# Reordered key/query transfers on the DMA queue, with matching reordering of the overlapped recurrence step on the vector, scalar and tensor engines

A Trainium2 kernel in raw Bass, reviewed for correctness before it was run.

## The reference

~~~python
import numpy as np
import jax
import jax.numpy as jnp
def _softmax(x, axis=-1):
    return jax.nn.softmax(x, axis=axis)
def _gelu(x):
    return jax.nn.gelu(x, approximate=True)
def _silu(x):
    return jax.nn.silu(x)
def _sigmoid(x):
    return jax.nn.sigmoid(x)
def _layernorm(x, axis=-1, eps=1e-05):
    m = jnp.mean(x, axis=axis, keepdims=True)
    v = jnp.var(x, axis=axis, keepdims=True)
    return (x - m) / jnp.sqrt(v + eps)
def _scatter_add(tgt, idx, src, axis=0):
    return tgt.at[idx].add(src)
def _segment_sum(src, seg, n):
    return jax.ops.segment_sum(src, seg, n)
kernel_name = 'mk_macaron_d1_jaxref_r8_473f1d'
def setup_inputs(seed: int=0):
    np.random.seed(seed)
    _w = jnp.asarray
    def _L0_attn_setup():
        import jax, jax.numpy as jnp
        import numpy as np
        B, T, D, H, K, V, F = (4, 512, 128, 8, 128, 128, 512)
        EPS = 1e-05
        def layernorm(x, w, b):
            m = jnp.mean(x, -1, keepdims=True)
            v = jnp.var(x, -1, keepdims=True)
            return (x - m) * jax.lax.rsqrt(v + EPS) * w + b
        def l2norm(x):
            return x * jax.lax.rsqrt(jnp.sum(x * x, -1, keepdims=True) + 1e-06)
        def gdn_recurrence(q, k, v, alpha, beta):
            qT = jnp.moveaxis(q, 1, 0)
            kT = jnp.moveaxis(k, 1, 0)
            vT = jnp.moveaxis(v, 1, 0)
            aT = jnp.moveaxis(alpha, 1, 0)
            bT = jnp.moveaxis(beta, 1, 0)
            def step(S, inp):
                q_t, k_t, v_t, a_t, b_t = inp
                kS = jnp.einsum('bhk,bhkv->bhv', k_t, S)
                bk = (b_t[..., None] * k_t)[..., :, None]
                S = a_t[..., None, None] * (S - bk * kS[..., None, :]) + bk * v_t[..., None, :]
                o = jnp.einsum('bhk,bhkv->bhv', q_t, S)
                return (S, o)
            S0 = jnp.zeros((q.shape[0], H, K, V), q.dtype)
            _, oT = jax.lax.scan(step, S0, (qT, kT, vT, aT, bT))
            return jnp.moveaxis(oT, 0, 1)
        key = jax.random.key(seed)
        ks = jax.random.split(key, 12)
        s = 0.02
        return {'x': jax.random.normal(ks[0], (B, T, D), jnp.float32), 'Wq': jax.random.normal(ks[1], (D, H * K), jnp.float32) * s, 'Wk': jax.random.normal(ks[2], (D, H * K), jnp.float32) * s, 'Wv': jax.random.normal(ks[3], (D, H * V), jnp.float32) * s, 'Wb': jax.random.normal(ks[4], (D, H), jnp.float32) * s, 'Wa': jax.random.normal(ks[5], (D, H), jnp.float32) * s, 'Wo': jax.random.normal(ks[6], (H * V, D), jnp.float32) * s, 'ln1_w': jnp.ones((D,), jnp.float32), 'ln1_b': jnp.zeros((D,), jnp.float32), 'ln2_w': jnp.ones((D,), jnp.float32), 'ln2_b': jnp.zeros((D,), jnp.float32), 'W1': jax.random.normal(ks[7], (D, F), jnp.float32) * s, 'b1': jnp.zeros((F,), jnp.float32), 'W2': jax.random.normal(ks[8], (F, D), jnp.float32) * s, 'b2': jnp.zeros((D,), jnp.float32)}
    _L0_attn_in = _L0_attn_setup()
    def _L0_ffn_setup():
        import jax, jax.numpy as jnp
        import numpy as np
        D_IN, D_HID = (128, 512)
        def _ternary(key, shape):
            return jax.random.randint(key, shape, -1, 2).astype(jnp.float32)
        def _tlin(x, w, s):
            return jnp.einsum('bsi,oi->bso', x, w) * s
        key = jax.random.key(seed)
        ks = jax.random.split(key, 12)
        inv = lambda fan: 1.0 / np.sqrt(fan).astype(np.float32)
        return {'x': jax.random.normal(ks[0], (4, 256, D_IN), dtype=jnp.float32), 'w1_w': _ternary(ks[1], (D_HID, D_IN)), 'w1_s': jax.random.uniform(ks[2], (D_HID,), dtype=jnp.float32) * inv(D_IN), 'w2_w': _ternary(ks[3], (D_HID, D_IN)), 'w2_s': jax.random.uniform(ks[4], (D_HID,), dtype=jnp.float32) * inv(D_IN), 'h1_w': _ternary(ks[5], (D_HID, D_HID)), 'h1_s': jax.random.uniform(ks[6], (D_HID,), dtype=jnp.float32) * inv(D_HID), 'h2_w': _ternary(ks[7], (D_HID, D_HID)), 'h2_s': jax.random.uniform(ks[8], (D_HID,), dtype=jnp.float32) * inv(D_HID), 'w3_w': _ternary(ks[9], (D_IN, D_HID)), 'w3_s': jax.random.uniform(ks[10], (D_IN,), dtype=jnp.float32) * inv(D_HID)}
    _L0_ffn_in = _L0_ffn_setup()
    _d = {'L0_attn_x': _L0_attn_in['x'], 'L0_attn_Wq': _L0_attn_in['Wq'], 'L0_attn_Wk': _L0_attn_in['Wk'], 'L0_attn_Wv': _L0_attn_in['Wv'], 'L0_attn_Wb': _L0_attn_in['Wb'], 'L0_attn_Wa': _L0_attn_in['Wa'], 'L0_attn_Wo': _L0_attn_in['Wo'], 'L0_attn_ln1_w': _L0_attn_in['ln1_w'], 'L0_attn_ln1_b': _L0_attn_in['ln1_b'], 'L0_attn_ln2_w': _L0_attn_in['ln2_w'], 'L0_attn_ln2_b': _L0_attn_in['ln2_b'], 'L0_attn_W1': _L0_attn_in['W1'], 'L0_attn_b1': _L0_attn_in['b1'], 'L0_attn_W2': _L0_attn_in['W2'], 'L0_attn_b2': _L0_attn_in['b2'], 'L0_ffn_w1_w': _L0_ffn_in['w1_w'], 'L0_ffn_w1_s': _L0_ffn_in['w1_s'], 'L0_ffn_w2_w': _L0_ffn_in['w2_w'], 'L0_ffn_w2_s': _L0_ffn_in['w2_s'], 'L0_ffn_h1_w': _L0_ffn_in['h1_w'], 'L0_ffn_h1_s': _L0_ffn_in['h1_s'], 'L0_ffn_h2_w': _L0_ffn_in['h2_w'], 'L0_ffn_h2_s': _L0_ffn_in['h2_s'], 'L0_ffn_w3_w': _L0_ffn_in['w3_w'], 'L0_ffn_w3_s': _L0_ffn_in['w3_s']}
    _x0 = _d['L0_attn_x']
    _d['L0_attn_x'] = jax.random.normal(jax.random.fold_in(jax.random.key(seed), 1), (8, 512, 128), dtype=_x0.dtype)
    del _x0
    return _d
def reference(L0_attn_x, L0_attn_Wq, L0_attn_Wk, L0_attn_Wv, L0_attn_Wb, L0_attn_Wa, L0_attn_Wo, L0_attn_ln1_w, L0_attn_ln1_b, L0_attn_ln2_w, L0_attn_ln2_b, L0_attn_W1, L0_attn_b1, L0_attn_W2, L0_attn_b2, L0_ffn_w1_w, L0_ffn_w1_s, L0_ffn_w2_w, L0_ffn_w2_s, L0_ffn_h1_w, L0_ffn_h1_s, L0_ffn_h2_w, L0_ffn_h2_s, L0_ffn_w3_w, L0_ffn_w3_s):
    def _L0_attn_ref(x, Wq, Wk, Wv, Wb, Wa, Wo, ln1_w, ln1_b, ln2_w, ln2_b, W1, b1, W2, b2):
        import jax, jax.numpy as jnp
        import numpy as np
        B, T, D, H, K, V, F = (4, 512, 128, 8, 128, 128, 512)
        EPS = 1e-05
        def layernorm(x, w, b):
            m = jnp.mean(x, -1, keepdims=True)
            v = jnp.var(x, -1, keepdims=True)
            return (x - m) * jax.lax.rsqrt(v + EPS) * w + b
        def l2norm(x):
            return x * jax.lax.rsqrt(jnp.sum(x * x, -1, keepdims=True) + 1e-06)
        def gdn_recurrence(q, k, v, alpha, beta):
            qT = jnp.moveaxis(q, 1, 0)
            kT = jnp.moveaxis(k, 1, 0)
            vT = jnp.moveaxis(v, 1, 0)
            aT = jnp.moveaxis(alpha, 1, 0)
            bT = jnp.moveaxis(beta, 1, 0)
            def step(S, inp):
                q_t, k_t, v_t, a_t, b_t = inp
                kS = jnp.einsum('bhk,bhkv->bhv', k_t, S)
                bk = (b_t[..., None] * k_t)[..., :, None]
                S = a_t[..., None, None] * (S - bk * kS[..., None, :]) + bk * v_t[..., None, :]
                o = jnp.einsum('bhk,bhkv->bhv', q_t, S)
                return (S, o)
            S0 = jnp.zeros((q.shape[0], H, K, V), q.dtype)
            _, oT = jax.lax.scan(step, S0, (qT, kT, vT, aT, bT))
            return jnp.moveaxis(oT, 0, 1)
        b, t, _ = x.shape
        n = layernorm(x, ln1_w, ln1_b)
        q = l2norm(jax.nn.silu(n @ Wq).reshape(b, t, H, K))
        k = l2norm(jax.nn.silu(n @ Wk).reshape(b, t, H, K))
        v = jax.nn.silu(n @ Wv).reshape(b, t, H, V)
        beta = jax.nn.sigmoid(n @ Wb)
        alpha = jax.nn.sigmoid(n @ Wa)
        o = gdn_recurrence(q, k, v, alpha, beta).reshape(b, t, H * V) @ Wo
        x = x + o
        h = layernorm(x, ln2_w, ln2_b)
        x = x + (jax.nn.gelu(h @ W1 + b1, approximate=False) @ W2 + b2)
        return x
    def _L0_ffn_ref(x, w1_w, w1_s, w2_w, w2_s, h1_w, h1_s, h2_w, h2_s, w3_w, w3_s):
        import jax, jax.numpy as jnp
        import numpy as np
        D_IN, D_HID = (128, 512)
        def _ternary(key, shape):
            return jax.random.randint(key, shape, -1, 2).astype(jnp.float32)
        def _tlin(x, w, s):
            return jnp.einsum('bsi,oi->bso', x, w) * s
        h = jax.nn.silu(_tlin(x, w1_w, w1_s)) * _tlin(x, w2_w, w2_s)
        h = jax.nn.gelu(_tlin(h, h1_w, h1_s), approximate=False)
        h = jax.nn.gelu(_tlin(h, h2_w, h2_s), approximate=False)
        return _tlin(h, w3_w, w3_s)
    x = L0_attn_x
    x = x + 0.5 * _L0_ffn_ref(_layernorm(x, axis=-1), L0_ffn_w1_w, L0_ffn_w1_s, L0_ffn_w2_w, L0_ffn_w2_s, L0_ffn_h1_w, L0_ffn_h1_s, L0_ffn_h2_w, L0_ffn_h2_s, L0_ffn_w3_w, L0_ffn_w3_s)
    x = x + _L0_attn_ref(_layernorm(x, axis=-1), L0_attn_Wq, L0_attn_Wk, L0_attn_Wv, L0_attn_Wb, L0_attn_Wa, L0_attn_Wo, L0_attn_ln1_w, L0_attn_ln1_b, L0_attn_ln2_w, L0_attn_ln2_b, L0_attn_W1, L0_attn_b1, L0_attn_W2, L0_attn_b2)
    x = x + 0.5 * _L0_ffn_ref(_layernorm(x, axis=-1), L0_ffn_w1_w, L0_ffn_w1_s, L0_ffn_w2_w, L0_ffn_w2_s, L0_ffn_h1_w, L0_ffn_h1_s, L0_ffn_h2_w, L0_ffn_h2_s, L0_ffn_w3_w, L0_ffn_w3_s)
    return x
_drawn_inputs = setup_inputs
def setup_inputs(seed=0):
    import zlib
    import numpy as np
    out = dict(_drawn_inputs(seed))
    spreads = {'L0_attn_ln1_w': (1.0, 0.2),
     'L0_attn_ln1_b': (0.0, 0.1),
     'L0_attn_ln2_w': (1.0, 0.2),
     'L0_attn_ln2_b': (0.0, 0.1),
     'L0_attn_b1': (0.0, 0.1),
     'L0_attn_b2': (0.0, 0.1)}
    factors = {}
    for name, (base, spread) in spreads.items():
        noise = np.random.default_rng([zlib.crc32(name.encode()), seed]).standard_normal(out[name].shape)
        drawn = base * np.exp(spread * noise) if base else spread * noise
        out[name] = jnp.asarray(drawn.astype(out[name].dtype))
    for name, factor in factors.items():
        out[name] = (out[name] * factor).astype(out[name].dtype)
    return out
~~~

## The kernel before

This version passed the check below.

Parts that the change does not touch are left out, as marked.

~~~python
from contextlib import ExitStack
import concourse.bass as bass
from concourse import mybir
B, T, D, H, HID = 8, 512, 128, 8, 512
C = 128
NC = T // C
U = NC * H
KB = HID // 128
BS = 32
NBLK = C // BS
EPS_LN, EPS_L2 = 1e-5, 1e-6
NEG = -1e30
RSQRT_STEPS = 11
ALL = range(KB)
FFN_SLOTS = 5 * KB
JOIN_SLOTS = [6, 8, 10, 12, 14, 16, 18]
LATE_SLOTS = [10, 12, 14, 16, 17, 18, 19]
ALONE = ([(c, i) for c in range(NC) for i in (2, 3)] + [(c, i) for c in range(NC) for i in (0, 1)]
         + [(c, i) for c in range(NC) for i in (4, 5)])
STEP_ORDER = (2, 3, 0, 1, 4, 5)
NG = NC + 1
JOIN_BANKS = (6, 7)
def place(b, c, i):
    return ALONE.index((c, i)) if b == 0 else 6 * c + STEP_ORDER.index(i)
def at_end(b, c):
    return (b, c) == (B - 1, NC - 1)
def build_program(nc, d):
    f32, f32r, bf16, i32 = mybir.dt.float32, mybir.dt.float32r, mybir.dt.bfloat16, mybir.dt.int32
    ALU, ACT, AX = mybir.AluOpType, mybir.ActivationFunctionType, mybir.AxisListType
    ctx = ExitStack()
    with ctx:
        def sb(name, shape, dt=f32):
            return ctx.enter_context(nc.sbuf_tensor(name, shape, dt))
        def sem(name):
            return ctx.enter_context(nc.semaphore(name))
# ... lines 36 to 75 left out
        V = sb("V", [128, U, 128])
        KD = sb("KD", [128, U - H, 128])
        KT = sb("KT", [128, U, 128])
        QET = sb("QET", [128, U, 128])
        R = sb("R", [128, U, 128])
        MT = sb("MT", [128, U, 128])
        TB = sb("TB", [128, U, 64])
# ... lines 83 to 114 left out
        bank = [ctx.enter_context(nc.psum_tensor(f"bank{i}", [128, 512], f32)) for i in range(8)]
        def heads(bk):
            return bk[:, :].rearrange("p (h n) -> p h n", h=4)
        def gated(n, b):
# ... lines 119 to 133 left out
        blocks_out = nc.dram_tensor("blocks_out", [NBLK, U, BS, BS], f32).ap()
        t_back = nc.dram_tensor("t_back", [NBLK, U, BS, BS], f32).ap()
        g_rows = nc.dram_tensor("g_rows", [U, C], f32).ap()
        k_rows = nc.dram_tensor("k_rows", [NC, 128, H * 128], f32).ap()
        q_rows = nc.dram_tensor("q_rows", [NC, 128, H * 128], f32).ap()
        e_rows = nc.dram_tensor("e_rows", [U, C], f32).ap()
        r_back = nc.dram_tensor("r_back", [NBLK, U, BS, BS], f32).ap()
# ... lines 141 to 161 left out
        F = {"f1": ffn_sems("f1"), "f2": ffn_sems("f2")}
# ... lines 163 to 198 left out
        STEPS = [(("p32", (0, 0)), ("p32", (1, 0))), (("p32", (0, 1)), ("p32", (1, 1))),
# ... lines 200 to 202 left out
        NS = len(STEPS)
        AHEAD = NS - 2
# ... lines 205 to 220 left out
        def _(sp):
# ... lines 222 to 241 left out
            for dst, src in ((wba[:, 0:H], d["Wb"]), (wba[:, H:], d["Wa"]),
# ... lines 243 to 246 left out
                sp.dma_start(dst, src).then_inc(ld_a, 16)
            def grow_in(b, c):
                if c == 0:
                    sp.wait_ge(g_out, b * 16 + 16)
# ... lines 251 to 254 left out
            def blocks(b, c):
                sp.wait_ge(p_dk, b * 2 * NC + 2 * c + 2)
                for p in range(NBLK):
                    r = slice(BS * p, BS * p + BS)
# ... lines 259 to 265 left out
            def blocks_in(b):
                sp.wait_ge(b_out, b * 256 + 256)
                sp.dma_start(blkA[:, :], blocks_out.rearrange("p u j i -> (p u) (j i)")).then_inc(b_in, 16)
            def k_store(b, c):
                sp.wait_ge(k_turned, (b - 1) * NC + c + 1)
                sp.dma_start(k_rows[c, :, :], R[:, H * c:H * c + H, :].rearrange("p h n -> p (h n)")).then_inc(k_out, 16)
            def k_load(b, c):
# ... lines 273 to 276 left out
                for k in range(NBLK):
                    sp.dma_start(KT[BS * k:BS * k + BS, H * c:H * c + H, :].rearrange("x u (r p) -> x u r p", r=NBLK),
                                 blocked[k]).then_inc(k_in[c % 2], 16)
            def q_store(b, c):
                sp.wait_ge(q_turned, (b - 1) * NC + c + 1)
                sp.dma_start(q_rows[c, :, :], mid[:, :]).then_inc(q_out, 16)
            def q_load(b, c):
                sp.wait_ge(q_out, 16 * ((b - 1) * NC + c + 1))
                blocked = q_rows[c, :, :].rearrange("(r x) (u k p) -> k x u r p", r=NBLK, u=H, k=NBLK)
                for k in range(NBLK):
                    sp.dma_start(QET[BS * k:BS * k + BS, H * c:H * c + H, :].rearrange("x u (r p) -> x u r p", r=NBLK),
                                 blocked[k]).then_inc(q_in[c % 2], 16)
            def e_store(b):
                sp.wait_ge(n_eT, b)
                if b > 1:
                    sp.wait_ge(e_in, 16 * (b - 1) * (NC - 1))
                sp.dma_start(e_rows, eT[:, :]).then_inc(e_out, 16)
            def e_load(b, c):
                if c == 1:
                    sp.wait_ge(e_out, 16 * b)
                    sp.wait_ge(F["f1"]["hid"], KB * min(b + 2, B))
                else:
                    sp.wait_ge(p_qe, b * (NC - 1) + c - 1)
                sp.dma_start(erow, e_rows[H * c:H * c + H, :].rearrange("h i -> (h i)").partition_broadcast(128)
                             ).then_inc(e_in, 16)
            def P(b):
                k_store(b, 0), k_load(b, 0), grow_in(b, 1)
                for c in range(1, NC):
                    blocks(b, c - 1)
                    if not at_end(b, c):
                        k_store(b, c)
                    q_store(b, c - 1)
                    if not at_end(b, c):
                        k_load(b, c)
                    if c == 1:
                        e_store(b)
                    if c < NC - 1:
                        grow_in(b, c + 1)
                    q_load(b, c - 1)
                blocks(b, NC - 1), blocks_in(b)
                q_store(b, NC - 1), q_load(b, NC - 1), e_load(b, 1)
            def P_alone():
                for c in range(NC):
                    blocks(0, c)
                blocks_in(0)
            def scaled_rows(b):
                e_load(b, 2), e_load(b, 3)
            def back(b):
                sp.wait_ge(b_prod, b * 2 * (BS - 1) + 2 * (BS - 1))
                sp.dma_start(t_back.rearrange("p u i c -> (p u) (i c)"), blkT[:, :]).then_inc(b_Tout, 16)
                sp.wait_ge(b_R, b + 1)
                sp.dma_start(r_back.rearrange("p u c i -> (p u) (c i)"), blkA[:, :]).then_inc(b_Rout, 16)
                sp.wait_ge(b_Tout, b * 16 + 16)
                if b == 0:
                    sp.wait_ge(a_TB, 1)
                for p, col in ((0, 0), (2, 0), (1, BS)):
                    sp.dma_start(TB[BS * p:BS * p + BS, :, col:col + BS],
                                 t_back[p, :, :, :].rearrange("u i c -> i u c")).then_inc(b_TB, 16)
                sp.wait_ge(b_Rout, b * 16 + 16)
                for p in range(NBLK):
                    r = slice(BS * p, BS * p + BS)
                    sp.dma_start(R[r, :, r], r_back[p, :, :, :].rearrange("u c i -> c u i")).then_inc(b_Rin, 16)
            def rows(b):
# ... lines 340 to 345 left out
            for c in range(NC):
                gate_rows(MT, c, a_gate[c])
            for c in range(1, NC):
                gate_rows(QET, c, a_rows[c])
            load_xin(2), load_x1(1), P_alone(), back(0), rows(1), grow_in(1, 0)
            for t in range(1, B - 2):
                P(t), load_x1(t + 1), load_xin(t + 2), back(t), scaled_rows(t), rows(t + 1), store(t - 1), grow_in(t + 1, 0)
# ... lines 353 to 356 left out
        def _(pool):
# ... lines 358 to 429 left out
            def M_residual(b):
                pool.wait_ge(s_xa, b * NC + NC)
                pool.wait_ge(x1_moved, b + 1)
                pool.tensor_tensor(x1m[:, :, :], xa[:, :, :], x1m[:, :, :], ALU.add).then_inc(m_xab, 1)
            def M_bias(b):
                pool.wait_ge(m_xab, b + 1)
                pool.tensor_tensor(x1m[:, :, :], x1m[:, :, :],
                                   b2row[:, :].unsqueeze(1).to_broadcast([128, NC, D]), ALU.add).then_inc(m_xab2, 1)
            def SP(s, p):
# ... lines 439 to 445 left out
                if p is not None:
                    norm(p, NC)
                    pool.wait_ge(p_dk, p * 2 * NC + 2 * NC)
                M_bias(s)
                if p is not None:
# ... lines 451 to 460 left out
        def _(dve):
            def rsqrt(done, b, x, y, ta, tb):
# ... lines 463 to 466 left out
                for i in range(3):
# ... lines 468 to 473 left out
                    dve.scalar_tensor_tensor(out=y, in0=tb, scalar=1.5, in1=y, op0=ALU.add, op1=ALU.mult
                                             ).then_inc(done, 1)
            def moments(s, b, x, eps=EPS_LN):
                for c in range(NC):
                    last = dve.bn_stats(s.st[:, c, :], x[:, c, :])
# ... lines 479 to 488 left out
                dve.wait_ge(s.sq, b + 1)
                dve.tensor_tensor(s.ve[:, :], s.ve[:, :], s.ta[:, :], ALU.add).then_inc(s.var, 1)
            def normed(s, b, x, out):
                dve.wait_ge(s.newton, b * RSQRT_STEPS + RSQRT_STEPS)
                for c in range(NC):
                    last = dve.tensor_scalar(out[:, c, :], x[:, c, :], s.mean[:, c:c + 1], s.rs[:, c:c + 1],
                                             ALU.subtract, ALU.mult)
                last.then_inc(s.rows, 1)
            def inverse(s, b):
                dve.wait_ge(s.var, b + 1)
                rsqrt(s.newton, b, s.ve[:, :], s.rs[:, :], s.ta[:, :], s.tb[:, :])
            def layernorm(s, b, x, out):
                moments(s, b, x), inverse(s, b), normed(s, b, x, out)
            def LN_F1(b):
                dve.wait_ge(ld_x, b * 16 + 16)
                layernorm(ln_f["f1"], b, xin, xin)
            def LN_F2(b):
                dve.wait_ge(m_x2, b + 1)
                layernorm(ln_f["f2"], b, x2, xn)
            def LN_M_moments(b):
                dve.wait_ge(s_xa, b * NC + NC)
                moments(ln_m, b, xa), inverse(ln_m, b)
            def LN_M_rows(b):
                dve.wait_ge(m_xab, b + 1)
                normed(ln_m, b, xa, xa)
            def gating(n, b, o):
                f = F[n]
                dve.wait_ge(f["gate"], b * 2 * KB + 2 * o + 2)
                dve.wait_ge(f["silu"], b * KB + o + 1)
                dve.scalar_tensor_tensor(out=gated(n, b)[:, o, :], in0=bank[gate_bank(n, b, o) + 1][:, :], scalar=s2[:, o:o + 1],
                                         in1=gate_out(n, b, o), op0=ALU.mult, op1=ALU.mult).then_inc(f["hid"], 1)
            def result(n, b, x):
                f = F[n]
                dve.wait_ge(f["l4"], b + 1)
                dve.tensor_tensor(xn[:, :, :], heads(bank[4]), s3row[:, :].unsqueeze(1).to_broadcast([128, NC, D]),
                                  ALU.mult).then_inc(f["sc"], 1)
                dve.wait_ge(f["sc"], b + (2 if n == "f2" else 1))
                dve.tensor_tensor(x[:, :, :], xn[:, :, :], x[:, :, :], ALU.add).then_inc(f["res"], 1)
            def F1_result(b):
                dve.wait_ge(ld_x1, b * 16 + 16)
                result("f1", b, x1)
            def N(b):
                N_moments(b), N_newton(b), N_rows(b, xn1, NC, ln_n.rows), N_rows(b, n0, 0, n_n0)
# ... lines 532 to 577 left out
            def unit_blocks(b):
# ... lines 579 to 582 left out
                dve.memset(blkT[:, 0:BS * BS:BS + 1], 1.0).then_inc(b_init, 1)
            def squares(b, g):
                lo, hi = H if g == NC else 0, H if g == 0 else 2 * H
                dve.wait_ge(p_silu, b * 6 * NC + (6 * g + 2 if g < NC else 6 * g - 2))
# ... lines 587 to 596 left out
                dve.scalar_tensor_tensor(out=ssq[:, lo:hi], in0=bss[:, lo:hi, 0], scalar=EPS_L2, in1=bss[:, lo:hi, 1],
                                         op0=ALU.add, op1=ALU.add).then_inc(p_ssq, 1)
            def unit_k(b, c):
                dve.wait_ge(p_norm, (b - 1) * NG + c + 1)
                dve.tensor_tensor(krow[c], krow[c], rnorm[:, 0:H].unsqueeze(2).to_broadcast([128, H, 128]), ALU.mult
# ... lines 602 to 606 left out
                dve.transpose(R[:, H * c:H * c + H, :].rearrange("p h n -> p (h n)"), krow[c].rearrange("p h n -> p (h n)")
                              ).then_inc(k_turned, 1)
            def unit_q(b, c):
                u = slice(H * c, H * c + H)
                n = (b - 1) * NC + c
# ... lines 612 to 648 left out
            def decayed_k0(c):
                dve.wait_ge(d_exp, c + 1)
                for g in range(2):
                    u = slice(H * c + 4 * g, H * c + 4 * g + 4)
                    dve.wait_ge(p_kk, 2 * c + g + 1)
                    dve.tensor_tensor(R[:, u, :], heads(bank[(4, 6)[g]]), MT[:, u, :], ALU.mult).then_inc(p_dk, 1)
            def decayed_q0(c):
                for g in range(2):
                    u = slice(H * c + 4 * g, H * c + 4 * g + 4)
                    dve.wait_ge(p_kq, 2 * c + g + 1)
                    dve.tensor_tensor(MT[:, u, :], heads(bank[(5, 2)[g]]), MT[:, u, :], ALU.mult).then_inc(p_dq, 1)
            def scaled_q0(c):
                u = slice(H * c, H * c + H)
                dve.wait_ge(d_eg, c)
                dve.wait_ge(p_trc, 2 * NC + 2 * c + 2)
                dve.tensor_tensor(QET[:, u, :], qT, QET[:, u, :], ALU.mult).then_inc(p_qe, 1)
            def P_alone():
                moments0(1, 0)
                gating("f1", 1, 3)
                for c in range(1, NC):
                    moments0(1, c)
                norms0(1), unit_k0(0)
                for c in range(1, NC):
                    mask0(c), unit_k0(c)
                for c in range(NC):
                    decayed_k0(c)
                for c in range(NC):
                    moments0(0, c)
                norms0(0)
                dve.wait_ge(F["f1"]["l2"], 2 * KB)
                dve.memset(TB[0:BS, :, BS:2 * BS], 0.0).then_inc(a_TB, 1)
                F1_result(1), decayed_q0(0), N_moments(1), decayed_q0(1), scaled_q0(1), N_newton(1), N_rows(1, xn1, NC, ln_n.rows)
                decayed_q0(2), scaled_q0(2), N_rows(1, n0, 0, n_n0), decayed_q0(3), scaled_q0(3)
            def decayed_k(b, c):
                dve.wait_ge(d_exp, b * NC + c + 1)
                for g in range(2):
                    u = slice(H * c + 4 * g, H * c + 4 * g + 4)
                    dve.wait_ge(p_kk, b * 2 * NC + 2 * c + g + 1)
                    dve.tensor_tensor(R[:, u, :], heads(bank[6 + g]), MT[:, u, :], ALU.mult).then_inc(p_dk, 1)
            def decayed_q(b, c, g):
                u = slice(H * c + 4 * g, H * c + 4 * g + 4)
                dve.wait_ge(p_kq, b * 2 * NC + 2 * c + g + 1)
                dve.tensor_tensor(MT[:, u, :], heads(bank[6 + g]), MT[:, u, :], ALU.mult).then_inc(p_dq, 1)
            def M_result(b):
                dve.wait_ge(m_xab2, b + 1)
                if b > 0:
                    dve.wait_ge(st_out, b * 16)
                dve.wait_ge(m_down, b + 1)
                dve.tensor_tensor(x2[:, :, :], heads(bank[6]), x1m[:, :, :], ALU.add).then_inc(m_x2, 1)
            def move(b):
                if b > 0:
                    dve.wait_ge(m_x2, b)
                dve.wait_ge(n_n0, b + 1)
                dve.tensor_copy(xa[:, :, :], n0[:, :, :])
                dve.tensor_copy(x1m[:, :, :], x1[:, :, :]).then_inc(x1_moved, 1)
            def joined(b, k, banks=JOIN_BANKS):
                src, dst, factor = join_result(k, 0, banks)
                dve.wait_ge(j_full, b * 2 * NS + 2 * k + 1)
                dve.tensor_scalar(dst, src, factor, None, ALU.mult).then_inc(j_dve, 1)
            def rhs(b, c, g):
                dve.wait_ge(s_ks, b * 6 + 2 * (c - 1) + g + 1)
                for h in range(4):
                    u = H * c + 4 * g + h
                    last = dve.scalar_tensor_tensor(out=V[:, u, :], in0=heads(bank[g])[:, h, :], scalar=egn[:, u:u + 1],
                                                    in1=V[:, u, :], op0=ALU.mult, op1=ALU.add)
                last.then_inc(s_rhs, 1)
            def new_state(b, c, g):
                dve.wait_ge(s_up, b * 6 + 2 * c + g + 1)
                if c == 0:
                    dve.tensor_copy(state[:, 4 * g:4 * g + 4, :], heads(bank[g])).then_inc(s_S, 1)
                    return
                for h in range(4):
                    hh = 4 * g + h
                    last = dve.scalar_tensor_tensor(out=state[:, hh, :], in0=state[:, hh, :],
                                                    scalar=egC[:, H * c + hh:H * c + hh + 1],
                                                    in1=heads(bank[g])[:, h, :], op0=ALU.mult, op1=ALU.add)
                last.then_inc(s_S, 1)
            def attended(b, c):
                dve.wait_ge(s_y, b * NC + c + 1)
                if c == 0:
                    dve.wait_ge(x1_moved, b + 1)
                dve.tensor_tensor(xa[:, c, :], bank[2][:, 0:D], xa[:, c, :], ALU.add).then_inc(s_xa, 1)
            def SP_first(s, p):
                if p is not None:
                    unit_blocks(p)
                joined(s, AHEAD), new_state(s, 0, 0)
                if p is not None:
                    squares(p, 0)
                new_state(s, 0, 1)
                if p == 1:
                    LN_F1(2)
                if p is not None:
                    unit_k(p, 0)
                joined(s, AHEAD + 1), attended(s, 0)
            def SP_step(s, p, c):
                rhs(s, c, 0), rhs(s, c, 1)
                if p is not None:
                    squares(p, c)
                if c < NC - 1:
                    new_state(s, c, 0), new_state(s, c, 1)
                if p is not None:
                    decayed_k(p, c - 1)
                    unit_k(p, c), unit_q(p, c - 1)
                attended(s, c)
            def SP(s, p, f1):
                SP_first(s, p)
                for c in range(1, NC):
                    SP_step(s, p, c)
                LN_M_moments(s)
                if f1 is None:
                    if p is not None:
                        decayed_k(p, NC - 1)
                    LN_M_rows(s)
                    if p is not None:
                        squares(p, NC), unit_q(p, NC - 1)
                    M_result(s), LN_F2(s)
                    if p is not None:
                        move(p), carry(p)
                    return
                gating("f1", f1, 0), LN_M_rows(s), gating("f1", f1, 1), decayed_k(p, NC - 1)
                gating("f1", f1, 2), gating("f1", f1, 3), squares(p, NC), unit_q(p, NC - 1)
                M_result(s), move(p), carry(p), LN_F2(s)
            def F1_end(f1):
                p = f1 - 1
                decayed_q(p, 0, 0), decayed_q(p, 0, 1), decayed_q(p, 1, 0), decayed_q(p, 1, 1)
                gating("f2", f1 - 2, 0), decayed_q(p, 2, 0), gating("f2", f1 - 2, 1)
                decayed_q(p, 2, 1), decayed_q(p, 3, 0), decayed_q(p, 3, 1), F1_result(f1)
            LN_F1(0)
            dve.wait_ge(ld_w, 3 * 16)
            for o in range(KB):
                gating("f1", 0, o)
            dve.wait_ge(ld_h, 5 * 16)
            dve.tensor_scalar(s3row[:, :], s3row[:, :], 0.5, None, ALU.mult).then_inc(F["f2"]["sc"], 1)
            dve.wait_ge(F["f2"]["sc"], 1)
            unit_blocks(0), LN_F1(1)
            F1_result(0), N_moments(0), N_newton(0), N_rows(0, xn1, NC, ln_n.rows), gating("f1", 1, 0), N_rows(0, n0, 0, n_n0)
            gates_abs(0), gating("f1", 1, 1), move(0), gates_log(0), gating("f1", 1, 2), cumulated(0)
            P_alone()
            gates_abs(1), gates_log(1), cumulated(1)
            for k in range(AHEAD):
                joined(0, k)
            carry(0)
            for t in range(1, B - 2):
                SP(t - 1, t, t + 1)
                F1_end(t + 1)
                gating("f2", t - 1, 2), gating("f2", t - 1, 3), N(t + 1)
                joined(t, 0), joined(t, 1), LN_F1(t + 2), joined(t, 2), joined(t, 3)
                gates_abs(t + 1), joined(t, 4), gates_log(t + 1), joined(t, 5), cumulated(t + 1), joined(t, 6)
                result("f2", t - 1, x2)
            SP(B - 3, B - 2, B - 1), F1_end(B - 1)
            gating("f2", B - 3, 2), gating("f2", B - 3, 3), N(B - 1)
            for k in range(4):
                joined(B - 2, k)
# ... lines 802 to 817 left out
        def _(act):
            def input_T(n, b):
                act.wait_ge(F[n]["tr"], b + 1)
                act.activation(xT[:, :], bank[0][:, :], ACT.Copy).then_inc(F[n]["xT"], 1)
            def silus_F(n, b, blocks=ALL):
                f = F[n]
                if n == "f1" and b > 1 and 0 in blocks:
                    act.wait_ge(p_qe, (b - 1) * (NC - 1))
                for o in blocks:
# ... lines 827 to 829 left out
                    act.activation(gate_out(n, b, o), bank[gate_bank(n, b, o)][:, :], ACT.Silu, scale=s1[:, o:o + 1]
                                   ).then_inc(f["silu"], 1)
            def gelus2(n, b, pair):
                for i in range(2):
# ... lines 834 to 874 left out
            def F2(b, with_join, with_n):
                for s in range(FFN_SLOTS):
# ... lines 877 to 886 left out
                    if with_n and s == 18:
                        exps(b + 2)
            def decays(b, c):
                if c == 0:
                    act.wait_ge(n_bias, b + 1)
# ... lines 892 to 895 left out
                last.then_inc(d_exp, 1)
            def silu(b, c, i):
                n = place(b, c, i)
                act.wait_ge(p_proj, b * 6 * NC + n + 1)
# ... lines 900 to 902 left out
                dst = (QET[:, u, :], krow[c][:, 4 * (i % 2):4 * (i % 2) + 4, :], V[:, u, :])[i // 2]
                act.activation(dst, heads(bank[4 + n % 2]), ACT.Silu).then_inc(p_silu, 1)
            def copy_T(b, c, g):
                u = slice(H * c + 4 * g, H * c + 4 * g + 4)
                act.wait_ge(p_tr, 4 * NC + g + 1)
                act.activation(KT[:, u, :], heads(bank[6 + g]), ACT.Copy).then_inc(p_trc, 1)
            def solved(b, c, g):
                u = slice(H * c + 4 * g, H * c + 4 * g + 4)
                act.wait_ge(s_w, b * 8 + 2 * c + g + 1)
                act.activation(V[:, u, :], heads(bank[g]), ACT.Copy).then_inc(s_wc, 1)
            def output_T(b, c, g):
                act.wait_ge(s_o, b * 8 + 2 * c + g + 1)
                act.activation(oT[:, 4 * g:4 * g + 4, :], heads(bank[2 + g]), ACT.Copy).then_inc(s_oc, 1)
            def M_input(b):
                act.wait_ge(m_tr, b + 1)
# ... lines 918 to 922 left out
            def silus0(c, x):
                for g in range(2):
                    n = place(0, c, 2 * x + g)
                    act.wait_ge(p_proj, n + 1)
                    dst = krow[c][:, 4 * g:4 * g + 4, :] if x == 1 else V[:, H * c + 4 * g:H * c + 4 * g + 4, :]
                    act.activation(dst, heads(bank[lone_bank(n)]), ACT.Silu).then_inc(p_silu, 1)
            def copies0(x, c):
                for g in range(2):
# ... lines 931 to 933 left out
                    dst = KT[:, H * c + 4 * g:H * c + 4 * g + 4, :] if x else qT[:, 4 * g:4 * g + 4, :]
                    act.activation(dst, heads(bank[lone_turn(x, g)]), ACT.Copy).then_inc(p_trc, 1)
            def unit_q0(c):
                act.wait_ge(a_qnorm, RSQRT_STEPS)
# ... lines 938 to 941 left out
            def growth0(c):
                u = slice(H * c, H * c + H)
                act.wait_ge(a_rows[c], 16)
                act.activation(QET[:, u, :], QET[:, u, :], ACT.Exp).then_inc(d_eg, 1)
            def P_alone():
                silus_F("f1", 1, (3,))
                for c in range(NC):
                    silus0(c, 1)
                exps(0), decays(0, 0), copies0(1, 0), decays(0, 1), copies0(1, 1), decays(0, 2), copies0(1, 2), copies0(1, 3)
                decays(0, 3)
                act.wait_ge(p_kd, NC - 1)
                gelus2("f1", 1, 0), gelus2("f1", 1, 1)
                for c in range(NC):
                    silus0(c, 0)
                for c in range(1, NC):
                    growth0(c)
                gelus3("f1", 1, 0), unit_q0(0), gelus3("f1", 1, 1), copies0(0, 0), unit_q0(1), unit_q0(2), copies0(0, 1)
                silus0(0, 2), unit_q0(3), copies0(0, 2), silus0(1, 2), copies0(0, 3), silus0(2, 2), silus0(3, 2), N_T(1)
                N_logs(1), silu(1, 0, 2), silu(1, 0, 3), joined(0, 0), silu(1, 0, 0), joined(0, 1), silu(1, 0, 1)
                for k in range(2, AHEAD):
                    joined(0, k)
            def SP_first(s, p):
                solved(s, 0, 0), solved(s, 0, 1)
                early = p is None or p == 1
                if not early:
                    silu(p, 0, 2), silu(p, 0, 3)
                joined(s, AHEAD)
                if not early:
                    silu(p, 0, 0), silu(p, 0, 1)
                output_T(s, 0, 0), output_T(s, 0, 1), joined(s, AHEAD + 1)
                if p is not None:
                    silu(p, 0, 4), silu(p, 0, 5)
                    if p == 1:
                        exps(1)
                    decays(p, 0)
            def SP_step(s, p, c, f1):
                if p is not None:
                    silu(p, c, 2), silu(p, c, 3)
                solved(s, c, 0), solved(s, c, 1)
                if p is not None:
                    silu(p, c, 0), silu(p, c, 1)
                output_T(s, c, 0), output_T(s, c, 1)
                if p is not None:
                    silu(p, c, 4), silu(p, c, 5)
                    if c == NC - 1 and f1 is not None:
                        input_T("f1", f1)
                    if at_end(p, c):
                        copy_T(p, c, 0), copy_T(p, c, 1)
                    decays(p, c)
            def SP(s, p, f1):
                SP_first(s, p)
                for c in range(1, NC):
                    SP_step(s, p, c, f1)
                if f1 is not None:
                    silus_F("f1", f1)
                M_input(s), M_gelus(s)
            def F1(b):
                act.wait_ge(m_down, b - 1)
                gelus2("f1", b, 0), gelus2("f1", b, 1), gelus3("f1", b, 0), input_T("f2", b - 2), gelus3("f1", b, 1)
                act.wait_ge(q_out, 16 * NC * (b - 1))
                silus_F("f2", b - 2)
            act.wait_ge(ld_w, 3 * 16)
            input_T("f1", 0), silus_F("f1", 0)
            gelus2("f1", 0, 0), gelus2("f1", 0, 1), gelus3("f1", 0, 0), gelus3("f1", 0, 1)
            input_T("f1", 1), silus_F("f1", 1, (0, 1, 2)), N_T(0), N_logs(0)
            P_alone()
            for t in range(1, B - 1):
                SP(t - 1, t, t + 1), F1(t + 1), F2(t - 1, True, True)
            SP(B - 2, B - 1, None)
            input_T("f2", B - 2)
            act.wait_ge(q_out, 16 * NC * (B - 1))
            silus_F("f2", B - 2), F2_late(B - 2)
            SP(B - 1, None, None)
            input_T("f2", B - 1), silus_F("f2", B - 1), F2(B - 1, False, False)
        @block.tensor
        def _(pe):
# ... lines 1018 to 1034 left out
            def input_T(n, b):
                pe.wait_ge(ln_f[n].rows, b + 1)
                transposes(xn if n == "f2" else xin, F[n]["tr"])
            def layer1(n, b, o):
                f = F[n]
                if o == 0:
# ... lines 1041 to 1117 left out
            def turn(b, c, g):
                if g == 0:
                    pe.wait_ge(p_unit, b * NC + c + 1)
                pe.wait_ge(p_dk, b * 2 * NC + 2 * c - 1 + g)
                for h in range(4):
                    last = pe.transpose(bank[6 + g][:, 128 * h:128 * h + 128], krow[c][:, 4 * g + h, :], ident[:, :])
                last.then_inc(p_tr, 1)
            def keys_keys(b, c, g):
                if at_end(b, c):
                    pe.wait_ge(p_trc, 4 * NC + g + 1)
                elif g == 0:
                    pe.wait_ge(k_in[c % 2], 16 * NBLK * (2 * (b - 1) + c // 2 + 1))
                if c > 0:
                    pe.wait_ge(p_dk, b * 2 * NC + 2 * c - 1 + g)
                else:
                    pe.wait_ge((j_dve, j_act)[g], b * NS)
                for h in range(4):
                    u = H * c + 4 * g + h
                    last = pe.matmul(heads(bank[6 + g])[:, h, :], KT[:, u, :], KT[:, u, :], start=True, stop=True)
                last.then_inc(p_kk, 1)
            def keys_queries(b, c, g):
                if g == 0:
                    pe.wait_ge(q_in[c % 2], 16 * NBLK * (2 * (b - 1) + c // 2 + 1))
                if c == 0 and g == 0:
                    pe.wait_ge(m_x2, b)
                    pe.wait_ge(p_dk, b * 2 * NC + 2 * NC)
                if c > 0:
                    pe.wait_ge(p_dq, b * 2 * NC + 2 * c - 1 + g)
# ... lines 1146 to 1215 left out
            def SP_step(s, p, c, f1):
# ... lines 1217 to 1225 left out
                    update(s, c, 0), update(s, c, 1)
                elif p is not None:
                    proj(p, c, 0), proj(p, c, 1)
                if p is not None:
                    keys_keys(p, c - 1, 0), keys_keys(p, c - 1, 1)
                if c < NC - 1 and p is not None:
                    proj(p, c, 0), proj(p, c, 1)
                output(s, c, 0), output(s, c, 1)
                if p is not None:
                    proj(p, c, 4), proj(p, c, 5)
                    if c == NC - 1 and f1 is not None:
                        input_T("f1", f1)
                    if at_end(p, c):
                        turn(p, c, 0), turn(p, c, 1)
                attend(s, c)
            def SP_last(s, p, f1):
                if f1 is None and p is not None:
                    keys_keys(p, NC - 1, 0), keys_keys(p, NC - 1, 1)
                if f1 is not None:
                    layer1("f1", f1, 0)
                    pe.wait_ge(s_xa, s * NC + NC)
                    layer1("f1", f1, 1), layer1("f1", f1, 2), keys_keys(p, NC - 1, 0), keys_keys(p, NC - 1, 1)
                    layer1("f1", f1, 3)
                    pe.wait_ge(F["f1"]["silu"], f1 * KB + 3)
                pe.wait_ge(ln_m.rows, s + 1)
                transposes(xa, m_tr)
                if f1 is not None:
                    pe.wait_ge(p_silu, p * 6 * NC + 6 * NC)
                else:
                    pe.wait_ge(s_xa, s * NC + NC)
                    M_up(s, None), M_down(s, p)
                    if p is not None:
                        keys_queries(p, 0, 0), keys_queries(p, 0, 1)
            def SP(s, p, f1):
                SP_first(s, p)
                for c in range(1, NC):
                    SP_step(s, p, c, f1)
                SP_last(s, p, f1)
            def proj0(c, x):
                for g in range(2):
                    n = place(0, c, 2 * x + g)
                    if 2 <= n < 16:
                        pe.wait_ge(p_silu, n - 1)
                    if n == 8:
                        pe.wait_ge(p_trc, 2 * NC)
                    if n == 9:
                        pe.wait_ge(p_dk, 2 * NC)
                    if n in (0, 1):
                        pe.wait_ge((n_nT, F["f1"]["hid"])[n], (1, KB + 2)[n])
# ... lines 1275 to 1296 left out
            def keys_keys0(c):
                for g in range(2):
                    pe.wait_ge(p_trc, 2 * c + g + 1)
                    if c > 0:
                        pe.wait_ge(p_dk, 2 * c - 1 + g)
                    elif g == 0:
                        pe.wait_ge(n_bias, 1)
                    for h in range(4):
                        u = H * c + 4 * g + h
                        last = pe.matmul(heads(bank[(4, 6)[g]])[:, h, :], KT[:, u, :], KT[:, u, :], start=True, stop=True)
                    last.then_inc(p_kk, 1)
            def keys_queries0(c):
                for g in range(2):
# ... lines 1310 to 1318 left out
            def f1_slots(*slots):
                for s in slots:
                    if s == 4 * KB:
                        pe.wait_ge(p_dk, 2 * NC)
                    slot("f1", 1, s)
            def P_alone():
# ... lines 1325 to 1362 left out
            def M_down(b, p):
                if p is not None:
                    pe.wait_ge(p_dk, p * 2 * NC + 2 * NC)
                for k in range(KB):
                    pe.wait_ge(m_gelu, b * KB + k + 1)
# ... lines 1368 to 1434 left out
def kernel(**inputs):
# ... lines 1436 to 1452 left out
    for name, v in host.items():
        arrays["in_" + name] = np.ascontiguousarray(v)
        aps[name] = nc.dram_tensor("in_" + name, v.shape, mybir.dt.from_np(v.dtype), kind="ExternalInput").ap()
    aps["out"] = nc.dram_tensor("out_x", (B, T, D), mybir.dt.float32, kind="ExternalOutput").ap()
# ... lines 1457 to 1460 left out
~~~

## The change

The change shortens the critical path of the stage that finishes batch element s while preparing p = s + 1. On the DMA queue, key stores go ahead of block extraction, gate rows go ahead of query stores, and query loads wait until the keys are finished. The vector engine interleaves `unit_k` with the two halves of `decayed_k`, splits the layernorm inverse from its moments, and moves the third chunk's `unit_q` out of the step loop. The scalar engine delays each `decays` by one step, and the tensor engine issues all four first-layer blocks before the last keys product.

~~~diff
--- before.py
+++ after.py
@@ -301,20 +301,23 @@
                              ).then_inc(e_in, 16)
             def P(b):
                 k_store(b, 0), k_load(b, 0), grow_in(b, 1)
                 for c in range(1, NC):
+                    if not at_end(b, c):
+                        k_store(b, c)
                     blocks(b, c - 1)
                     if not at_end(b, c):
-                        k_store(b, c)
-                    q_store(b, c - 1)
-                    if not at_end(b, c):
                         k_load(b, c)
+                    if c < NC - 1:
+                        grow_in(b, c + 1)
                     if c == 1:
                         e_store(b)
                     if c < NC - 1:
-                        grow_in(b, c + 1)
-                    q_load(b, c - 1)
+                        q_store(b, c - 1)
                 blocks(b, NC - 1), blocks_in(b)
+                q_store(b, NC - 2)
+                for c in range(NC - 1):
+                    q_load(b, c)
                 q_store(b, NC - 1), q_load(b, NC - 1), e_load(b, 1)
             def P_alone():
                 for c in range(NC):
                     blocks(0, c)
@@ -506,9 +509,11 @@
                 dve.wait_ge(m_x2, b + 1)
                 layernorm(ln_f["f2"], b, x2, xn)
             def LN_M_moments(b):
                 dve.wait_ge(s_xa, b * NC + NC)
-                moments(ln_m, b, xa), inverse(ln_m, b)
+                moments(ln_m, b, xa)
+            def LN_M_inverse(b):
+                inverse(ln_m, b)
             def LN_M_rows(b):
                 dve.wait_ge(m_xab, b + 1)
                 normed(ln_m, b, xa, xa)
             def gating(n, b, o):
@@ -678,14 +683,13 @@
                 dve.wait_ge(F["f1"]["l2"], 2 * KB)
                 dve.memset(TB[0:BS, :, BS:2 * BS], 0.0).then_inc(a_TB, 1)
                 F1_result(1), decayed_q0(0), N_moments(1), decayed_q0(1), scaled_q0(1), N_newton(1), N_rows(1, xn1, NC, ln_n.rows)
                 decayed_q0(2), scaled_q0(2), N_rows(1, n0, 0, n_n0), decayed_q0(3), scaled_q0(3)
-            def decayed_k(b, c):
+            def decayed_k(b, c, g):
+                u = slice(H * c + 4 * g, H * c + 4 * g + 4)
                 dve.wait_ge(d_exp, b * NC + c + 1)
-                for g in range(2):
-                    u = slice(H * c + 4 * g, H * c + 4 * g + 4)
-                    dve.wait_ge(p_kk, b * 2 * NC + 2 * c + g + 1)
-                    dve.tensor_tensor(R[:, u, :], heads(bank[6 + g]), MT[:, u, :], ALU.mult).then_inc(p_dk, 1)
+                dve.wait_ge(p_kk, b * 2 * NC + 2 * c + g + 1)
+                dve.tensor_tensor(R[:, u, :], heads(bank[6 + g]), MT[:, u, :], ALU.mult).then_inc(p_dk, 1)
             def decayed_q(b, c, g):
                 u = slice(H * c + 4 * g, H * c + 4 * g + 4)
                 dve.wait_ge(p_kq, b * 2 * NC + 2 * c + g + 1)
                 dve.tensor_tensor(MT[:, u, :], heads(bank[6 + g]), MT[:, u, :], ALU.mult).then_inc(p_dq, 1)
@@ -746,28 +750,31 @@
                     squares(p, c)
                 if c < NC - 1:
                     new_state(s, c, 0), new_state(s, c, 1)
                 if p is not None:
-                    decayed_k(p, c - 1)
-                    unit_k(p, c), unit_q(p, c - 1)
+                    decayed_k(p, c - 1, 0), unit_k(p, c), decayed_k(p, c - 1, 1)
+                    if c < NC - 1:
+                        unit_q(p, c - 1)
                 attended(s, c)
             def SP(s, p, f1):
                 SP_first(s, p)
                 for c in range(1, NC):
                     SP_step(s, p, c)
                 LN_M_moments(s)
                 if f1 is None:
                     if p is not None:
-                        decayed_k(p, NC - 1)
-                    LN_M_rows(s)
+                        decayed_k(p, NC - 1, 0), decayed_k(p, NC - 1, 1)
+                    LN_M_inverse(s), LN_M_rows(s)
                     if p is not None:
-                        squares(p, NC), unit_q(p, NC - 1)
+                        unit_q(p, NC - 2), squares(p, NC), unit_q(p, NC - 1)
                     M_result(s), LN_F2(s)
                     if p is not None:
                         move(p), carry(p)
                     return
-                gating("f1", f1, 0), LN_M_rows(s), gating("f1", f1, 1), decayed_k(p, NC - 1)
-                gating("f1", f1, 2), gating("f1", f1, 3), squares(p, NC), unit_q(p, NC - 1)
+                gating("f1", f1, 0), LN_M_inverse(s), gating("f1", f1, 1), LN_M_rows(s)
+                decayed_k(p, NC - 1, 0), decayed_k(p, NC - 1, 1)
+                gating("f1", f1, 2), gating("f1", f1, 3)
+                unit_q(p, NC - 2), squares(p, NC), unit_q(p, NC - 1)
                 M_result(s), move(p), carry(p), LN_F2(s)
             def F1_end(f1):
                 p = f1 - 1
                 decayed_q(p, 0, 0), decayed_q(p, 0, 1), decayed_q(p, 1, 0), decayed_q(p, 1, 1)
@@ -972,29 +979,31 @@
                 if p is not None:
                     silu(p, 0, 4), silu(p, 0, 5)
                     if p == 1:
                         exps(1)
-                    decays(p, 0)
             def SP_step(s, p, c, f1):
                 if p is not None:
                     silu(p, c, 2), silu(p, c, 3)
                 solved(s, c, 0), solved(s, c, 1)
                 if p is not None:
-                    silu(p, c, 0), silu(p, c, 1)
+                    decays(p, c - 1), silu(p, c, 0), silu(p, c, 1)
                 output_T(s, c, 0), output_T(s, c, 1)
                 if p is not None:
                     silu(p, c, 4), silu(p, c, 5)
                     if c == NC - 1 and f1 is not None:
                         input_T("f1", f1)
                     if at_end(p, c):
                         copy_T(p, c, 0), copy_T(p, c, 1)
-                    decays(p, c)
             def SP(s, p, f1):
                 SP_first(s, p)
                 for c in range(1, NC):
                     SP_step(s, p, c, f1)
                 if f1 is not None:
-                    silus_F("f1", f1)
+                    silus_F("f1", f1, (0, 1))
+                if p is not None:
+                    decays(p, NC - 1)
+                if f1 is not None:
+                    silus_F("f1", f1, (2, 3))
                 M_input(s), M_gelus(s)
             def F1(b):
                 act.wait_ge(m_down, b - 1)
                 gelus2("f1", b, 0), gelus2("f1", b, 1), gelus3("f1", b, 0), input_T("f2", b - 2), gelus3("f1", b, 1)
@@ -1243,10 +1252,10 @@
                     keys_keys(p, NC - 1, 0), keys_keys(p, NC - 1, 1)
                 if f1 is not None:
                     layer1("f1", f1, 0)
                     pe.wait_ge(s_xa, s * NC + NC)
-                    layer1("f1", f1, 1), layer1("f1", f1, 2), keys_keys(p, NC - 1, 0), keys_keys(p, NC - 1, 1)
-                    layer1("f1", f1, 3)
+                    layer1("f1", f1, 1), layer1("f1", f1, 2), layer1("f1", f1, 3)
+                    keys_keys(p, NC - 1, 0), keys_keys(p, NC - 1, 1)
                     pe.wait_ge(F["f1"]["silu"], f1 * KB + 3)
                 pe.wait_ge(ln_m.rows, s + 1)
                 transposes(xa, m_tr)
                 if f1 is not None:
~~~

## The check

The check is the build for the chip, then a run in the instruction-level simulator with its race detector on. The run must end, and the outputs must be finite and agree with the reference within bounds. The ways it can end:

A. it passes
B. a data race: two accesses to the same memory (SBUF, PSUM or DRAM) that nothing orders, a PSUM bank conflict among them
C. a semaphore race: a wait that different increments can meet, or an increment or clear that is not ordered with a wait and can change what the wait sees
D. deadlock or hang: instructions wait on each other for ever, whether the build finds the cycle, the simulator stops, or the run times out
E. NaN or inf turns up in an output or on the way
F. wrong values: finite, but they differ from the reference by more than the check allows
G. a read of memory that was never written or still holds another tile's data, or an access out of bounds
H. the build refuses the kernel: no space, an operand or instruction that the hardware rules do not allow, or a check of the builder such as low-precision accumulation
I. the chip stops the program with an error

## The review, before the run

**1. Query loads and `q_in` (least trusted).** `q_load` increments `q_in[c % 2]` and waits only for `q_out`. Chunks 0 and 2 share `q_in[0]`, 4 × 16 = 64 per load. `keys_queries(b, 0, 0)` waits for 64·(2(b−1)+1), and chunk 2 waits for 64·(2(b−1)+2).
- The loads for chunks 0, 1 and 2 are now issued close together after `q_store(b, NC - 2)`. Load 2 still needs that store's `q_out`, but nothing waits for load 0 to land.
- If completions of one queue are not ordered, the chunk 0 wait can be met by increments from load 2. The Trainium skill's DMA page warns about two DMAs in flight sharing a semaphore.
- The earlier order had no visible wait between loads 0 and 2 either, only more elapsed time, and it passed. The new order is therefore safe if the detector orders one queue's DMAs, and exposed if it judges by actual overlap.
- A left-out wait on `q_in` inside `unit_q` would now deadlock, because load 0 follows the store that needs `unit_q(p, 2)`. No such wait is visible.

**2. `mid`.** `q_store` reads it after `q_turned`.
- `unit_q(p,1)` needs `q_store(b,0)`, which now follows `grow_in(b,2)`. If that load waits for the old MT reader, `output(s,2)` on the tensor engine, there is no cycle.
- A wait on `attended(s,2)` instead would close a cycle. The body of `grow_in` is left out.
- `unit_q(p,2)` needs `q_store(b,1)`, and `unit_q(p,3)` needs `q_store(b,2)`. `q_store(b,2)` is reachable, because `blocks(b,3)` ahead of it needs only `decayed_k(p,3,1)`, which precedes both `unit_q` calls on the vector engine; `q_store(b,1)` comes before `blocks(b,3)`.
- All four stores still occur, so `q_out` reaches 16·NC·(b−1) for `silus_F("f2", ...)`.

**3. Keys.** `k_store(b,c)` waits for `unit_k(p,c)`. `blocks(b,c-1)` waits for the second `decayed_k` half, which comes immediately after.
- `k_load(b,c)` still follows `blocks(b,c-1)`. That implies `keys_keys(b,c-1)` consumed its load, so the `k_in` pair stays ordered.
- `decayed_k` touches R chunk c−1 while `unit_k` writes chunk c. `p_dk` still counts g = 0 then 1, eight per element, matching `2 * c - 1 + g`.
- `turn` at the end needs those same counts and is reached.

**4. Delayed `decays`.** `decays(p,c-1)` now follows `solved(s,c)`, and the vector engine needs its `d_exp` only after `new_state`.
- Four calls per element remain: c = 1..3 in the steps give chunks 0..2, and `decays(p, NC - 1)` comes at the end.
- `grow_in(b,c+1)` still follows `blocks(b,c-1)`, so alternating gate semaphores would remain ordered.

**5. First-layer tail.** The tensor engine runs `layer1` 1, 2, 3 and then `keys_keys`.
- The waits for `s_xa` and for silu count `f1 * KB + 3` fit gate banks 0–1 and 2–3 in alternation. Block 3 then needs only `gating` 1, which precedes `decayed_k(p,3,0)`. The keys products use banks 6 and 7.
- If block 3 needed `gating` 2 there would be a cycle, but this bank plan does not require it.
- The scalar engine does `silus_F` (0,1), `decays`, then (2,3). `0 in blocks` keeps the `p_qe` guard.

**6. `rnorm` and norms.** `unit_q(p, NC-2)` runs before `squares(p, NC)`, whose `p_ssq` precedes the overwrite by `norm(p, NC)`. `p_norm` stays at five per element.

**7. Layernorm.** `inverse` waits for `s.var`. `gating` or `decayed_k` in between touches none of its buffers. `LN_M_inverse` runs on both paths, including p = None.

**Numerics, shapes.** The arithmetic, operands and dtypes are the same, so wrong values or a build refusal is unlikely. The at_end element keeps its separate path.

The main suspicion is not closed by a wait, but it existed in the passing version in the same formal sense.

A 0.48, B 0.07, C 0.24, D 0.15, E 0.01, F 0.02, G 0.01, H 0.01, I 0.01

Forecast: A

## The result

The version failed with a semaphore race.

~~~text
SemaphoreRace: PE (I-9266) waits for semaphore $212 q_in0 >= 64, which can be met by SP (I-194) (incremented it to 16), SP (I-195) (incremented it to 32), SP (I-196) (incremented it to 48), SP (I-197) (incremented it to 64) and also by SP (I-204) (incremented it to 80), SP (I-205) (incremented it to 96), SP (I-206) (incremented it to 112), SP (I-207) (incremented it to 128): on hardware the wait may pass after either.
~~~

## The repair

A later version passed the same check. Against the failing version:

~~~diff
--- before.py
+++ after.py
@@ -279,19 +279,19 @@
                                  blocked[k]).then_inc(k_in[c % 2], 16)
             def q_store(b, c):
                 sp.wait_ge(q_turned, (b - 1) * NC + c + 1)
                 sp.dma_start(q_rows[c, :, :], mid[:, :]).then_inc(q_out, 16)
             def q_load(b, c):
                 sp.wait_ge(q_out, 16 * ((b - 1) * NC + c + 1))
                 blocked = q_rows[c, :, :].rearrange("(r x) (u k p) -> k x u r p", r=NBLK, u=H, k=NBLK)
                 for k in range(NBLK):
                     sp.dma_start(QET[BS * k:BS * k + BS, H * c:H * c + H, :].rearrange("x u (r p) -> x u r p", r=NBLK),
-                                 blocked[k]).then_inc(q_in[c % 2], 16)
+                                 blocked[k]).then_inc(q_in[c // (NC - 1)], 16)
             def e_store(b):
                 sp.wait_ge(n_eT, b)
                 if b > 1:
                     sp.wait_ge(e_in, 16 * (b - 1) * (NC - 1))
                 sp.dma_start(e_rows, eT[:, :]).then_inc(e_out, 16)
             def e_load(b, c):
                 if c == 1:
                     sp.wait_ge(e_out, 16 * b)
                     sp.wait_ge(F["f1"]["hid"], KB * min(b + 2, B))
@@ -1139,21 +1139,22 @@
                 if c > 0:
                     pe.wait_ge(p_dk, b * 2 * NC + 2 * c - 1 + g)
                 else:
                     pe.wait_ge((j_dve, j_act)[g], b * NS)
                 for h in range(4):
                     u = H * c + 4 * g + h
                     last = pe.matmul(heads(bank[6 + g])[:, h, :], KT[:, u, :], KT[:, u, :], start=True, stop=True)
                 last.then_inc(p_kk, 1)
             def keys_queries(b, c, g):
-                if g == 0:
-                    pe.wait_ge(q_in[c % 2], 16 * NBLK * (2 * (b - 1) + c // 2 + 1))
+                if c == NC - 1 and g == 0:
+                    pe.wait_ge(q_in[1], 16 * NBLK * b)
                 if c == 0 and g == 0:
+                    pe.wait_ge(q_in[0], 16 * NBLK * (NC - 1) * b)
                     pe.wait_ge(m_x2, b)
                     pe.wait_ge(p_dk, b * 2 * NC + 2 * NC)
                 if c > 0:
                     pe.wait_ge(p_dq, b * 2 * NC + 2 * c - 1 + g)
                 for h in range(4):
                     u = H * c + 4 * g + h
                     last = pe.matmul(heads(bank[6 + g])[:, h, :], KT[:, u, :], QET[:, u, :], start=True, stop=True)
                 last.then_inc(p_kq, 1)
             def state_keys(b, c, g):
~~~

## Which parts matter

Each of these was run through the same check:

- only the part of the repair at lines 288 to 288 (from `blocked[k]).then_inc(q_in[c % 2], 16)`) of the failing version: failed with a semaphore race, as before
- only the part of the repair at lines 1148 to 1151 (from `if g == 0:`) of the failing version: deadlocked ("DeadlockException: Deadlock detected! / simulate(): machine quiescent with 12 timeline(s) still parked — deadlock: /   core 0 I-1268: parked on SemWait { wait: SyncWait { sync_type: semaphore, id: 207, ant_name: Some("p_kq"), wait_mode: sem_ge_imm, wait_value: Some(12), wait_reg: None }, receive_overhead_ns: 35 }")

## Why

**The fault.** `q_load` posts each of its four quarter transfers with `.then_inc(q_in[c % 2], 16)`, so chunks 0 and 2 share `q_in[0]`. The change gathers the loads into

`for c in range(NC - 1):` / `q_load(b, c)`

after `q_store(b, NC - 2)`. Loads 0, 1 and 2 are then issued with only their `sp.wait_ge(q_out, ...)` between them. Those waits concern stores 0, 1 and 2, all issued before load 0. Nothing the SP waits for between load 0 and load 2 concerns load 0 or any later transfer, so load 2 may be in flight together with load 0.

**The message.** The wait in `keys_queries` is `16 * NBLK * (2 * (b - 1) + c // 2 + 1)`. For b = 1, c = 0 it is 16·4·1 = 64, the reported value. I-194 to I-197 take `q_in0` from 16 to 64, which is load 0. I-204 to I-207 take it from 80 to 128, which is load 2. The six numbers between fit load 1's wait and four transfers, plus load 2's wait. If transfers of load 2 complete before some of load 0, the count reaches 64 with part of chunk 0 of `QET` not yet written.

**The earlier order.** There, `q_store(b, 1)` and `q_store(b, 2)` were issued after `q_load(b, 0)`, and `q_load(b, 1)` and `q_load(b, 2)` waited for them through `q_out`. So before load 2 the SP had waited for transfers issued later than load 0. That is the visible difference. No printed line of that version waits for load 0 itself before load 2 is issued. Whether the detector accepted it because of those waits, because load 0 had landed in simulated time, or because of a line left out, is not settled.

**The repair.** `q_in[c // (NC - 1)]` puts loads 0, 1 and 2 on `q_in[0]` and load 3 on `q_in[1]`. The tensor engine waits once, before chunk 0, for `16 * NBLK * (NC - 1) * b`, which is 192 per element and the total of all three loads. Before chunk 3 it waits for `16 * NBLK * b`. Chunks 1 and 2 follow chunk 0's wait in program order.

No partial mixture can reach a total. Loads of element b + 1 cannot add to it early. Their stores need that element's `unit_q`, which follows `decayed_q` of element b on the vector engine, and that waits for `p_kq`. This is a cure, not a silencing. Its price is that chunk 0 also waits for chunks 1 and 2.

**The parts.** Both halves are needed.
- The load line alone still races. The old wait for 64 on `q_in[0]` now faces 192 increments from three loads. The old chunk 3 wait for 128 on `q_in[1]` would also get only 64 in element 1, but the race is reported first.
- The wait lines alone deadlock. The tensor engine waits in `keys_queries(1, 0, 0)` for `q_in[0]` ≥ 192, while the old loads of P(1) give only 2·64 = 128. The next increments stand in P(2). On the SP that comes after `scaled_rows(1)`, whose `e_load(1, 2)` waits for `p_qe` ≥ 1·3 + 1 = 4.
- The printed `p_kq` value 12 fits both halves of chunk 1 of element 1 (8 from element 0, then 9 to 12). The owner of I-1268 is not shown. The vector engine's own `decayed_q` would stop earlier, at 9.

**Not involved.** The repair leaves the rest of the change as it was and passes: key stores moved ahead of `blocks`, split `decayed_k`, delayed `decays`, `LN_M_inverse`, the moved `unit_q`, and the reordered first-layer blocks. The new order of the loads also stays.

## On a chip

It can do harm: the wait for 64 can pass on increments of load 2 while part of chunk 0 of `QET` has not landed, and the first keys-queries product can then read stale values without any error. This rests on the Trainium skill's DMA page, which says that completion is not in issue order on one issuing engine and reports stale reads on trn2 when two transfers in flight share a semaphore. No run on a chip is shown.

## The review in hindsight

The review put the right place first, with the right semaphore, chunks and value, and still forecast A. The step that went wrong is "The earlier order had no visible wait between loads 0 and 2 either, only more elapsed time, and it passed", repeated at the end as "it existed in the passing version in the same formal sense".

The two orders were not compared wait by wait. In the old order `q_load(b, 1)` and `q_load(b, 2)` waited through `q_out` for stores issued after load 0. In the new order every such store precedes load 0. The printed diff shows this.

The review also left open "safe if the detector orders one queue's DMAs". The DMA page it cited says that completion on one issuing engine is not in issue order, which argues against relying on that. A suspicion that no line closed was settled by the predecessor's pass.

The remark about `unit_q` was sound for `unit_q(p, 2)`: a wait there for load 0 of the same element would deadlock, and the repair passes with that order unchanged.

## What to carry to other kernels

When transfers are moved closer together, list for each semaphore they share which completions the issuing engine has waited for between them; on a chip, a later transfer that has completed shows nothing about an earlier one on DMA engines that the later one does not use. A wait below the total of the increments that may be in flight can be met by the wrong transfers, even on one queue. Either wait for the total of all transfers on that semaphore, after checking that no later transfer can add to it before that wait is met, or make the issuing engine wait for the earlier transfer before it issues the later one, or give each transfer that may overlap its own, and change increments and waits together: here each half alone failed. That the earlier order passed proves nothing for the new one.
